# A change to a kernel

A Trainium2 kernel in raw Bass. Each change is traced through the code before it is run; then its result is given, and at the end why.

## The inputs

The reference program's inputs, by name, type and shape:

~~~text
x: float32 [32, 128, 128]
ctx_1024: float32 [32, 128, 128]
L0_xattn_Wq: float32 [128, 128]
L0_xattn_bq: float32 [128]
L0_xattn_Wk: float32 [128, 128]
L0_xattn_bk: float32 [128]
L0_xattn_Wv: float32 [128, 128]
L0_xattn_bv: float32 [128]
L0_xattn_Wo: float32 [128, 128]
L0_xattn_bo: float32 [128]
L0_ffn_conf_w: float32 [8, 128]
L0_ffn_conf_b: float32 [8]
L0_ffn_gate_w: float32 [8, 512, 128]
L0_ffn_up_w: float32 [8, 512, 128]
L0_ffn_down_w: float32 [8, 128, 512]
L0_ffn_wealth: float32 [8]
~~~

## The kernel

This version passes the check below. Parts that the changes do not touch are left out, as marked.

~~~python
from contextlib import ExitStack
import concourse.bass as bass
from concourse import mybir
ALU = mybir.AluOpType
ACT = mybir.ActivationFunctionType
AX_X = mybir.AxisListType.X
F32 = mybir.dt.float32
F16 = mybir.dt.float16
BF16 = mybir.dt.bfloat16
U32 = mybir.dt.uint32
I32 = mybir.dt.int32
P = 128
WSCALE = 64.0
EPS = 1e-5
def attention_moe_kernel(nc, x_tok, ctx_t, qk_pack, vo_pack, w_pack, out_tok):
    L, NB, D = x_tok.shape
    E, _, I3 = w_pack.shape
    I = I3 // 3
    H, HD = 16, D // 16
    UB = 4
    UNITS = NB // UB
    UT = UB * L
    CH = 64
    NCH = UB * L // CH
    RG = 4
    RJ = 2 * RG
    SPAN = L + CH
    IC = I // P
    HC = IC // 2
    TOP = 2
    NT = NB * L
    TB = 2
    TT = TB * P
    REGION = NT + TT
    ROW = D + 2
    BLOCKS = (NT * TOP + E * (P - 1)) // P
# ... lines 37 to 42 stand in the diff
    with ExitStack() as ctx:
        def sb(name, shape, dt=F32):
            return ctx.enter_context(nc.sbuf_tensor(name, shape, dt))
        def sem(name):
            return ctx.enter_context(nc.semaphore(name))
        ident = sb("ident", [P, P])
# ... lines 49 to 51 left out
        ones = sb("ones", [P, P])
# ... lines 53 to 60 left out
        Wv_s, Wo_s, bv_b, bo_b = (vo_s[:, k * P:(k + 1) * P] for k in range(4))
        confT, cb_b, wealth_b = (vo_s[:, 4 * P + k * E:4 * P + (k + 1) * E] for k in range(3))
# ... lines 63 to 81 left out
        oT = sb("oT", [P, UT])
# ... lines 83 to 88 left out
        x2hat = [sb(f"x2hat{i}", [P, UB, P]) for i in range(2)]
        x2T = sb("x2T", [P, UT])
        conf = sb("conf", [P, UB, E])
        conf_e = sb("conf_e", [P, UB, E])
# ... lines 93 to 101 left out
        before = sb("before", [P, E], BF16)
        earlier = sb("earlier", [P, P], BF16)
        ones_b = sb("ones_b", [P, P], BF16)
        region = sb("region", [P, E])
        rank = sb("rank", [P, UB, E])
        place = sb("place", [P, TOP, UB, E])
        rows_to = [sb(f"rows_to{i}", [P, TOP, UB], U32) for i in range(2)]
        pair_id = sb("pair_id", [P, UB, TOP], U32)
        unit_ids = sb("unit_ids", [P, UB, TOP], U32)
        unit_start = sb("unit_start", [P, UB, TOP], U32)
        token_rows = [sb(f"token_rows{i}", [P, UB, TOP, ROW]) for i in range(2)]
# ... lines 113 to 119 stand in the diff
        seg = sb("seg", [1, SEGS])
        seg_to = sb("seg_to", [1, SEGS])
        seg_base = sb("seg_base", [1, SEGS + 1])
        seg_step = sb("seg_step", [1, SEGS])
# ... lines 124 to 134 stand in the diff
        W = 3 * IC * P
        w_hi = sb("w_hi", [P, E * W], F16)
        w_lo = sb("w_lo", [P, E * W], F16)
        METAS = 8
# ... lines 139 to 150 left out
        by_expert = nc.dram_tensor("by_expert", (E * REGION + TT, ROW), F32, kind="Internal").ap()
        by_expert_halves = by_expert.bitcast(F16)
        by_token = nc.dram_tensor("by_token", (NT * TOP, D), F32, kind="Internal").ap()
        low_banks = [ctx.enter_context(nc.psum_tensor(f"bank{i}", [P, 512], F32)) for i in range(2)]
        scores4 = ctx.enter_context(nc.psum_tensor("scores4", [P, RG, 512], F32))
        high_banks = [ctx.enter_context(nc.psum_tensor(f"bank{i}", [P, 512], F32)) for i in range(6, 8)]
        bank = [b[:] for b in low_banks] + [scores4[:, r, :] for r in range(RG)] + [b[:] for b in high_banks]
# ... lines 158 to 189 left out
        x1_done = sem("x1_done")
# ... lines 191 to 197 left out
        x2T_copied = sem("x2T_copied")
# ... lines 199 to 204 left out
        lg_exp = sem("lg_exp")
        router = sem("router")
# ... lines 207 to 212 left out
        before_done = sem("before_done")
        rows_to_done = sem("rows_to_done")
        dispatched = [sem(f"dispatched{i}") for i in range(2)]
# ... lines 216 to 221 stand in the diff
        xgT_loaded = [sem(f"xgT_loaded{i}") for i in range(4)]
        meta_loaded = [sem(f"meta_loaded{i}") for i in range(METAS)]
        gate_ps = sem("gate_ps")
# ... lines 225 to 231 left out
        y_stored = [sem(f"y_stored{i}") for i in range(4)]
        y_loaded = [sem(f"y_loaded{i}") for i in range(UNITS)]
        sum_done = sem("sum_done")
# ... lines 235 to 244 stand in the diff
        def tiles(engine, step, ahead=0):
            for i in range(TILES + ahead):
                step(i, i % 4)
# ... lines 248 to 253 left out
        def stored_before(i):
            return 16 * TB * (i // 4) if not isinstance(i, int) else 16 * sum(size(j) for j in range(i % 4, i, 4))
        def meta_free(i):
            return 16 * sum(size(j) for j in range(i % 4, i - METAS + 1, 4))
        def at_least(i, n):
# ... lines 259 to 264 stand in the diff
            return isinstance(u, int) and u == UNITS - 1
        @block.sync
        def _(sp):
            def load_unit(u, par):
                if not (isinstance(u, int) and u < 2):
                    sp.wait_ge(x_loaded[par], 16 * ((u - par) // 2) if isinstance(u, int) else 16 * (u // 2))
                sp.dma_start(x_all[:, bass.ds(u * UB, UB), :], x_tok[:, bass.ds(u * UB, UB), :]).then_inc(x_loaded[par], 16)
# ... lines 272 to 280 left out
            sp.dma_start(qk_s[:], qk_pack).then_inc(qk_loaded, 16)
            sp.dma_start(vo_s[:], vo_pack).then_inc(const_loaded, 16)
# ... lines 283 to 285 left out
            for u in range(2, UNITS):
                load_unit(u, u % 2)
                load_w(u, u % 2)
# ... lines 289 to 301 stand in the diff
                if at_least(i, METAS):
                    sp.wait_ge(y_stored[k], meta_free(i))
                for rows in dispatched:
                    sp.wait_ge(rows, 16 * NB * TOP // 2)
                sp.dma_start_transpose(xgT[:, k, :, 0:size(i) * P], by_expert_halves[bass.ds(at, size(i) * P), 0:2 * D]).then_inc(xgT_loaded[k], 16)
                sp.dma_start(row_meta[:, i % METAS, 0:size(i)], by_expert[bass.ds(at, size(i) * P), D:D + 2].rearrange("(s p) r -> p s r", s=size(i))).then_inc(meta_loaded[i % METAS], 16)
            tiles(sp, load_tile)
            for k in range(4):
                sp.wait_ge(y_stored[k], 16 * sum(size(i) for i in range(k, TILES, 4)))
            back = by_token.rearrange("(u b t s) d -> u t b s d", u=UNITS, b=UB, s=TOP)
            for u in range(UNITS):
                sp.dma_start(y_back[u % 2][:, u // 2], back[u]).then_inc(y_loaded[u], 16)
            for u in range(UNITS):
                sp.wait_ge(out_done, u + 1)
# ... lines 316 to 318 left out
        def _(pool):
            n_made = [0]
            def made(ins):
                ins.then_inc(const_made, 1)
                n_made[0] += 1
                pool.wait_ge(const_made, n_made[0])
# ... lines 325 to 336 left out
            def tail_rows(u, par):
                pool.wait_ge(row_hi_done, u + 1)
                for s in range(TOP):
                    pool.tensor_tensor(row_halves[par][:, :, s, D:2 * D], x2hat[par][:], row_halves[par][:, :, s, 0:D], ALU.subtract).then_inc(row_lo_done, 1)
                if not first(u):
                    pool.wait_ge(id_next, u)
                pool.tensor_tensor(row_ids[par][:, :, :, D + 1], pair_id[:], unit_start[:], ALU.add).then_inc(row_id_done, 1)
            def dispatch(u, batches):
                if 0 in batches:
                    pool.wait_ge(row_lo_done, TOP * (u + 1))
                    pool.wait_ge(weights_done, TOP * (u + 1))
                    pool.wait_ge(rows_to_done, u + 1)
                    pool.wait_ge(row_id_done, u + 1)
                    pool.tensor_tensor(unit_start[:], unit_start[:], unit_ids[:], ALU.add).then_inc(id_next, 1)
                for b in batches:
                    for s in range(TOP):
                        pool.indirect_dma_start(by_expert, bass.IndirectOffsetOnAxis(ap=rows_to[u % 2][:, s, b:b + 1], axis=0),
                                                token_rows[u % 2][:, b, s, :], None).then_inc(dispatched[u % 2], 16)
# ... lines 355 to 372 left out
            for half in range(2):
                rows = slice(half * CH, half * CH + CH)
                made(pool.affine_select(causal[rows, :], causal[rows, :], [[1, CH]], ALU.is_ge, 0.0, base=0, channel_multiplier=-1))
            ones_h = ones[:, 0:H].rearrange("p (r j) -> p r j", r=RG)
            made(pool.affine_select(headsel[:], ones_h, [[-4 * HD, RG], [-HD, 4]], ALU.is_ge, 0.0, base=0, channel_multiplier=1))
            made(pool.affine_select(headsel[:], headsel[:], [[4 * HD, RG], [HD, 4]], ALU.is_ge, 0.0, base=HD - 1, channel_multiplier=-1))
            made(pool.iota(iota8[:], [[1, E]], base=0, channel_multiplier=0, allow_small_or_imprecise_dtypes=True))
            made(pool.memset(ones_b[:], 1.0))
# ... lines 381 to 387 stand in the diff
            made(pool.memset(seg_cols[:], float(3 * I)))
            made(pool.memset(seg_cols[:, E - 1:E], float(-(E - 1) * 3 * I)))
            made(pool.memset(cols_at[:, 0:1], 0))
            made(pool.memset(before[:], 0.0))
            made(pool.memset(unit_ids[:], TOP * UT))
            made(pool.memset(unit_start[:], 0))
            made(pool.memset(pad_row[:], 0.0))
# ... lines 395 to 411 stand in the diff
            def weights(u, par, m):
                act.wait_ge(w_loaded[par], 16 * (u // 2) + 16)
                act.activation(w_hi[:, bass.ds(u * (3 * I) + m * I, I)], w_raw[par][:, m, :], ACT.Copy, scale=WSCALE).then_inc(whi_done, 1)
            def norm(dst, u, rs, shift, done):
                for b in range(UB):
                    act.activation(dst[:, b, :], x_all[:, bass.ds(u * UB + b, 1), :].rearrange("p o d -> p (o d)"),
                                   ACT.Identity, bias=shift[:, b:b + 1], scale=rs[:, b:b + 1]).then_inc(done, 1)
# ... lines 419 to 423 left out
            def tail_norm(u, par):
                act.wait_ge(shift2_done, u + 1)
                if u >= 2:
                    act.wait_ge(row_lo_done, TOP * (u - 1))
                norm(x2hat[par], u, rstd2, shift2, x2hat_done)
# ... lines 429 to 431 left out
            def front_exp(u, m):
                ps, ready, bneg = ((bank[1], k_ps, bk_neg), (bank[0], q_ps, bq_neg))[m]
# ... lines 434 to 437 left out
            def front_keys(u, par, js):
# ... lines 439 to 441 left out
                for j in js:
                    act.activation(Kexp[par][:, :, j, :], kT[:].rearrange("p (c s) -> p c s", s=CH), ACT.Copy,
                                   scale=headmask[:, j:j + 1]).then_inc(kexp_done, 1)
            def off_scores(u, b):
                act.wait_ge(scores_ps, UB * u + b + 1)
                if b >= 2 or not first(u):
                    act.wait_ge(av_done, UB * u + b - 1)
                act.activation(Pm[:, b % 2, :, CH:L].rearrange("p (r j) t -> p r j t", r=RG),
# ... lines 450 to 456 stand in the diff
                    act.wait_ge(dispatched[par], 16 * UB * TOP * (u // 2))
# ... lines 458 to 464 stand in the diff
            def body(u, par):
                off_scores(u, 0)
# ... lines 467 to 492 left out
            act.wait_ge(const_dve, 5)
            front_exp(0, 0)
# ... lines 495 to 505 stand in the diff
                if at_least(i, 4):
                    act.wait_ge(y_stored[kk], stored_before(i))
                for s in range(size(i)):
                    act.activation(y_sb[:, kk, s, :], bank[6 + kk % 2][:, s * P:(s + 1) * P], ACT.Copy,
                                   scale=row_meta[:, i % METAS, s, 0:1]).then_inc(y_done, 1)
            def silu_of(i, q):
                step = blocks(i) + q
# ... lines 513 to 517 left out
            def high(i, k, q):
# ... lines 519 to 522 left out
                act.activation(hid_hi[:, k % 2, slot, :], hid[:, slot, :], ACT.Copy).then_inc(hi_done, 1)
            def tile_step(i, k):
                if before_end(i):
# ... lines 526 to 536 stand in the diff
        def _(dve):
            def stats(u, st, st_done):
                for b in range(UB):
                    dve.bn_stats(st[:, b, :], x_all[:, bass.ds(u * UB + b, 1), :].rearrange("p o d -> p (o d)")).then_inc(st_done, 1)
# ... lines 541 to 553 left out
            def tail_stats(u):
                dve.wait_ge(x1_done, u + 1)
                carry(2)
                stats(u, stats2, stats2_done)
            def tail_aggregate(u):
                dve.wait_ge(stats2_done, UB * (u + 1))
                carry(3)
                aggregate(mv2, stats2, mv2_done)
# ... lines 562 to 585 left out
            def mask_scores(u, b):
# ... lines 587 to 589 left out
                for at in (0, L):
                    dve.tensor_tensor(Pm[:, b % 2, :, at:at + CH].rearrange("p (r j) t -> p r j t", r=RG),
                                      score_groups[:, :, :, at:at + CH],
                                      causal[:].unsqueeze(1).unsqueeze(1).to_broadcast([P, RG, 2, CH]), ALU.mult).then_inc(diag_done, 1)
            def tail_o(u, par):
                dve.wait_ge(av_done, UB * (u + 1))
                dve.wait_ge(rz_done, u + 1)
                dve.tensor_tensor(oT[:], bank[6][:], Z[:], ALU.mult).then_inc(o_done, 1)
# ... lines 598 to 606 stand in the diff
                    step[0] = step[0] + 1
                    if wait:
                        dve.wait_ge(router, step[0])
                dve.wait_ge(lg_exp, u + 1)
                done(dve.tensor_scalar(conf[:], conf_e[:], 1.0, None, ALU.add))
                done(dve.reciprocal(conf_e[:], conf[:]))
                done(dve.tensor_tensor(bids[:], conf_e[:], wealth_b.unsqueeze(1).to_broadcast([P, UB, E]), ALU.mult))
                carry(4)
                for b in range(UB):
# ... lines 616 to 621 stand in the diff
                    done(dve.tensor_tensor(hot[:, s], iota8[:].unsqueeze(1).to_broadcast([P, UB, E]),
                                           topi[:, :, s:s + 1].to_broadcast([P, UB, E]), ALU.is_equal), wait=(s == 1))
                done(dve.tensor_tensor(chosen[:], hot[:, 0], hot[:, 1], ALU.add))
            def tail_weights(u):
                step = [ROUTER * u + 10]
                def done(ins):
                    ins.then_inc(router, 1)
                    step[0] = step[0] + 1
                    dve.wait_ge(router, step[0])
                dve.wait_ge(vexp_act, u + 1)
                done(dve.tensor_scalar(vdiff[:], vexp[:], 1.0, None, ALU.add))
                done(dve.reciprocal(wts[:], vdiff[:]))
                if u >= 2:
                    dve.wait_ge(dispatched[u % 2], 16 * UB * TOP * (u // 2))
                dve.tensor_scalar(token_rows[u % 2][:, :, 0, D], wts[:], 1.0 / WSCALE, None, ALU.mult).then_inc(weights_done, 1)
# ... lines 637 to 643 stand in the diff
                dve.tensor_tensor(place[:], hot[:], rank[:].unsqueeze(1).to_broadcast([P, TOP, UB, E]), ALU.mult).then_inc(placing, 1)
                dve.tensor_tensor(before[:], before[:], chosen_sum[:], ALU.add).then_inc(before_done, 1)
                dve.wait_ge(placing, 3 * u + 3)
                with nc.allow_low_precision(reason="a row's number is a whole number, exact in any of the types"):
                    dve.tensor_reduce(rows_to[u % 2][:], place[:], AX_X, ALU.add).then_inc(rows_to_done, 1)
            def weights(u, par, m):
# ... lines 650 to 663 stand in the diff
                    tail_aggregate(u - 1)
                if not last(u):
# ... lines 666 to 669 left out
                if not last(u):
                    elu_q(u + 1, 1 - par)
# ... lines 672 to 677 stand in the diff
                    tail_weights(u - 1)
                    tail_place(u - 1)
# ... lines 680 to 682 left out
            for b_c, b_n, b_1 in ((bk_c, bk_neg, bk_one), (bq_c, bq_neg, bq_one)):
                dve.tensor_scalar(b_n[:], b_c, -1.0, None, ALU.mult).then_inc(const_dve, 1)
# ... lines 685 to 688 left out
            dve.tensor_reduce(headmask[:], headsel[:].rearrange("p r j -> p j r"), AX_X, ALU.add).then_inc(const_dve, 1)
# ... lines 690 to 692 left out
            elu_k(0, 0)
            elu_q(0, 0)
# ... lines 695 to 737 stand in the diff
                dve.wait_ge(up_ps, step + 1)
                if at_least(i, 1):
                    dve.wait_ge(lo_done, step - 1)
                dve.scalar_tensor_tensor(hid[:, slot, :], bank[2 + slot], 1.0 / WSCALE, silu[:, slot, :],
                                         ALU.mult, ALU.mult).then_inc(hid_done, 1)
            def low(i, k, q):
                slot = half_slot(i, q)
                dve.wait_ge(hi_done, blocks(i) + q + 1)
                dve.tensor_tensor(hid_lo[:, k % 2, slot, :], hid[:, slot, :], hid_hi[:, k % 2, slot, :], ALU.subtract).then_inc(lo_done, 1)
            def tile_step(i, k):
# ... lines 748 to 755 stand in the diff
                xu = x_all[:, u * UB:(u + 1) * UB, :]
                dve.tensor_tensor(xu, xu, y_back[u % 2][:, u // 2, :, 0, :], ALU.add).then_inc(sum_done, 1)
                dve.wait_ge(sum_done, u + 1)
                dve.tensor_tensor(xu, xu, y_back[u % 2][:, u // 2, :, 1, :], ALU.add).then_inc(out_done, 1)
        @block.tensor
        def _(pe):
            def front_transpose_x(u):
                pe.wait_ge(xhat_done, UB * (u + 1))
                pe.wait_ge(vexp_done, 4 * u + 4)
                for b in range(UB):
                    ins = pe.transpose(bank[0][:, b * L:(b + 1) * L], xhat[:, b, :], ident[:])
# ... lines 767 to 773 left out
            def front_values(u, par, half):
# ... lines 775 to 777 left out
                for c in range(half * NCH // 2, (half + 1) * NCH // 2):
                    ps = bank[1 - half][:, (c % 4) * P:(c % 4 + 1) * P]
# ... lines 780 to 782 left out
            def scores(u, par, b):
# ... lines 784 to 788 left out
                for j in range(2):
                    for h in range(2):
                        c = 2 * b + h
                        at, n = (0, L) if h == 0 else (L, CH)
                        for r in range(RG):
                            rows = slice(32 * r, 32 * r + 32)
                            ins = pe.matmul(scores4[:, r, j * SPAN + at:j * SPAN + at + n], Kexp[par][rows, c, 2 * j:2 * j + 2, :],
                                            qT[par][rows, c * CH:c * CH + n], start=(j == 0 and h == 0), stop=True, skip_group_check=True)
                ins.then_inc(scores_ps, 1)
            def values(u, par, b):
# ... lines 799 to 803 left out
                for h in range(2):
                    c = 2 * b + h
                    at, n = (0, L) if h == 0 else (L, CH)
                    for j in range(2):
                        for r in range(RG):
                            ins = pe.matmul(bank[6][32 * r:32 * r + 32, c * CH:c * CH + n], Vexp[par][:, c, 2 * r:2 * r + 2, :].rearrange("p g k -> p (g k)")[:, 16 * j:16 * j + 32],
# ... lines 810 to 841 stand in the diff
                              chosen[:, b:b + 1, :].to_broadcast([P, UB - 1 - b, E]), start=False, stop=False, skip_group_check=True)
# ... lines 843 to 848 stand in the diff
                    front_project_k(u + 1, 1 - par)
                scores(u, par, 1)
# ... lines 851 to 880 left out
            front_values(1, 1, 1)
            scores(0, 0, 0)
# ... lines 883 to 894 stand in the diff
                per = IC // size(i)
                x_hi, x_lo = xgT[:, k, 0, 0:n], xgT[:, k, 1, 0:n]
                for q in range(size(i)):
# ... lines 898 to 900 left out
                    for m, ready in ((0, gate_ps), (1, up_ps)):
                        for c in range(per):
                            ps = bank[2 * m + slot][:, c * n:(c + 1) * n]
                            w = bass.ds(col + (m * I + (q * per + c) * P), P)
                            pe.matmul(ps, w_hi[:, w], x_hi, start=(c == 0), stop=False, skip_group_check=True)
                            pe.matmul(ps, w_hi[:, w], x_lo, start=False, stop=False, skip_group_check=True)
                            ins = pe.matmul(ps, w_lo[:, w], x_hi, start=False, stop=True, skip_group_check=True)
# ... lines 908 to 913 stand in the diff
                per = IC // size(i)
                for c in range(IC):
                    w = bass.ds(col + (2 * I + c * P), P)
                    slot = half_slot(i, c // per)
                    for s in range(size(i)):
                        ps = bank[6 + k % 2][:, s * P:(s + 1) * P]
# ... lines 920 to 922 left out
                        ins = pe.matmul(ps, hid_lo[:, k % 2, slot, h], w_hi[:, w], start=False, stop=(c == IC - 1), skip_group_check=True)
# ... lines 924 to 929 left out
            def tile_steps(i, n):
                cols = load_cols(i, n)
# ... lines 932 to 945 stand in the diff
    import numpy as _np
    import concourse.bacc as _bacc
# ... lines 948 to 952 left out
    def rows(name):
# ... lines 954 to 975 left out
~~~

## The check

Each version is built for the chip and then run in the instruction-level simulator with its race detector on. The run must end, and the outputs must be finite and agree with the reference within bounds. A version can fail by a data race, a semaphore race, a deadlock, NaN or inf, wrong values, a read of memory that it has not written, or a refusal by the build. The simulator fills memory that was never written with NaN and refuses most reads of bytes that still belong to an earlier tile.

## Change 1, to the kernel above

~~~diff
--- before.py
+++ after.py
@@ -37,6 +37,10 @@
     SINGLES = E + 1
     PAIRS = -(-(BLOCKS - SINGLES) // TB)
     TILES = PAIRS + SINGLES
+    FULL_UNITS = UNITS - 2
+    FULL = (FULL_UNITS * UT * TOP - E * (TT - 1)) // TT
+    LATER = TILES - FULL
+    LATER_PAIRS = PAIRS - FULL
     SEGS = 2 * E
     FAR = 4.0 * NT
     assert L == P and D == P and E == UNITS and HD == 8 and L == 2 * CH
@@ -113,7 +117,17 @@
         row_halves = [rows[:].rearrange("p b s r -> p (b s r)").bitcast(F16).rearrange("p (b s r) -> p b s r", b=UB, s=TOP) for rows in token_rows]
         row_ids = [rows[:].rearrange("p b s r -> p (b s r)").bitcast(U32).rearrange("p (b s r) -> p b s r", b=UB, s=TOP) for rows in token_rows]
         pad_row = sb("pad_row", [P, ROW])
-        count = sb("count", [1, E])
+        full_u = sb("full_u", [1, E], U32)
+        full = sb("full", [1, E])
+        full_to = sb("full_to", [1, E])
+        full_step = sb("full_step", [1, E])
+        full_no = sb("full_no", [1, FULL])
+        full_passed = sb("full_passed", [1, FULL, E])
+        full_rows = sb("full_rows", [1, FULL, E])
+        full_row = sb("full_row", [1, FULL])
+        full_col = sb("full_col", [1, FULL])
+        taken_to = sb("taken_to", [1, E + 1])
+        taken = sb("taken", [1, E])
         pad_at = sb("pad_at", [1, E], I32)
         blocks_u = sb("blocks_u", [1, E], U32)
         seg_u = sb("seg_u", [1, SEGS], U32)
@@ -124,11 +138,11 @@
         seg_cols = sb("seg_cols", [1, SEGS])
         single_no = sb("single_no", [1, SINGLES])
         single_from = sb("single_from", [1, 1])
-        block_at = sb("block_at", [1, TILES])
-        passed = sb("passed", [1, TILES, SEGS])
-        passed_by = sb("passed_by", [1, TILES, SEGS])
-        tile_row = sb("tile_row", [1, TILES])
-        tile_col = sb("tile_col", [1, TILES])
+        block_at = sb("block_at", [1, LATER])
+        passed = sb("passed", [1, LATER, SEGS])
+        passed_by = sb("passed_by", [1, LATER, SEGS])
+        tile_row = sb("tile_row", [1, LATER])
+        tile_col = sb("tile_col", [1, LATER])
         row_at = sb("row_at", [1, TILES], I32)
         cols_at = sb("cols_at", [1, 1 + TILES], I32)
         w_raw = [sb(f"w_raw{i}", [P, 3, I]) for i in range(2)]
@@ -216,6 +230,8 @@
         padded = sem("padded")
         count_ps = sem("count_ps")
         pad_at_done = sem("pad_at_done")
+        full_ps = sem("full_ps")
+        full_table = sem("full_table")
         table = sem("table")
         whi_done = sem("whi_done")
         wlo_done = sem("wlo_done")
@@ -235,10 +251,11 @@
         out_done = sem("out_done")
         stored = sem("stored")
         block = ctx.enter_context(nc.Block())
-        TABLE = 19
-        ROWS_AT = 16
+        FULL_TABLE = 11
+        TABLE = 22
+        ROWS_AT = 19
         N_EARLY = 10
-        N_MADE = 28
+        N_MADE = 30
         def units(engine, body):
             for u in range(UNITS):
                 body(u, u % 2)
@@ -259,6 +276,8 @@
             return not isinstance(i, int) or i >= n
         def before_end(i, n=TILES):
             return not isinstance(i, int) or i < n
+        def tail_bank(u):
+            return bank[4] if last(u) else bank[7]
         def first(u):
             return isinstance(u, int) and u == 0
         def last(u):
@@ -289,13 +308,23 @@
             sp.wait_ge(const_made, N_MADE)
             pad_rows = pad_row[:].unsqueeze(1).to_broadcast([P, TB, ROW])
             sp.dma_start(by_expert[E * REGION:E * REGION + TT, :].rearrange("(s p) r -> p s r", s=TB), pad_rows).then_inc(padded, 16)
-            sp.wait_ge(pad_at_done, 1)
-            for e in range(E):
-                at = sp.value_load(pad_at[0:1, e:e + 1], min_val=e * REGION, max_val=e * REGION + NT)
-                sp.dma_start(by_expert[bass.ds(at, TT), :].rearrange("(s p) r -> p s r", s=TB), pad_rows).then_inc(padded, 16)
-            sp.wait_ge(padded, 16 * (E + 1))
-            sp.wait_ge(table, ROWS_AT)
+            def pad():
+                sp.wait_ge(pad_at_done, 1)
+                for e in range(E):
+                    at = sp.value_load(pad_at[0:1, e:e + 1], min_val=e * REGION, max_val=e * REGION + NT)
+                    sp.dma_start(by_expert[bass.ds(at, TT), :].rearrange("(s p) r -> p s r", s=TB), pad_rows).then_inc(padded, 16)
             def load_tile(i, k):
+                if i == 0:
+                    sp.wait_ge(full_table, FULL_TABLE)
+                    for rows in dispatched:
+                        sp.wait_ge(rows, 16 * UB * TOP * FULL_UNITS // 2)
+                if i == FULL - 3:
+                    pad()
+                if i == FULL:
+                    sp.wait_ge(padded, 16 * (E + 1))
+                    sp.wait_ge(table, ROWS_AT)
+                    for rows in dispatched:
+                        sp.wait_ge(rows, 16 * NB * TOP // 2)
                 at = sp.value_load(row_at[0:1, bass.ds(i, 1)], min_val=0, max_val=E * REGION)
                 if at_least(i, 4):
                     sp.wait_ge(up_ps, blocks(i - 3))
@@ -381,7 +410,9 @@
             made(pool.affine_select(earlier[:], ones_b[:], [[1, P]], ALU.is_gt, 0.0, base=0, channel_multiplier=-1))
             made(pool.iota(region[:], [[REGION, E]], base=0, channel_multiplier=0, allow_small_or_imprecise_dtypes=True))
             made(pool.iota(pair_id[:], [[TOP * L, UB], [1, TOP]], base=0, channel_multiplier=TOP))
-            made(pool.iota(block_at[:, 0:PAIRS], [[TB, PAIRS]], base=0, channel_multiplier=0, allow_small_or_imprecise_dtypes=True))
+            made(pool.iota(full_no[:], [[TB, FULL]], base=0, channel_multiplier=0, allow_small_or_imprecise_dtypes=True))
+            made(pool.memset(taken_to[:], 0.0))
+            made(pool.iota(block_at[:, 0:LATER_PAIRS], [[TB, LATER_PAIRS]], base=0, channel_multiplier=0, allow_small_or_imprecise_dtypes=True))
             made(pool.iota(single_no[:], [[1, SINGLES]], base=0, channel_multiplier=0, allow_small_or_imprecise_dtypes=True))
             made(pool.iota(seg_base[:, 0:E], [[REGION, E]], base=0, channel_multiplier=0, allow_small_or_imprecise_dtypes=True))
             made(pool.memset(seg_base[:, SEGS:SEGS + 1], float(E * REGION)))
@@ -395,17 +426,19 @@
             made(pool.memset(pad_row[:, D + 1:D + 2], FAR))
             made(pool.tensor_copy(pad_row[:, D + 1:D + 2].bitcast(U32), pad_row[:, D + 1:D + 2]))
             units(pool, body)
-            dispatch(UNITS - 2, range(UB // 2))
+            dispatch(UNITS - 2, range(UB - 1))
             tail(UNITS - 1)
-            dispatch(UNITS - 2, range(UB // 2, UB))
-            tail_rows(UNITS - 1, (UNITS - 1) % 2)
-            dispatch(UNITS - 1, range(UB))
+            dispatch(UNITS - 2, range(UB - 1, UB))
             def tile_step(i, k):
                 pool.wait_ge(y_done, blocks(i + 1))
                 for s in range(size(i)):
                     pool.indirect_dma_start(by_token, bass.IndirectOffsetOnAxis(ap=row_number[:, i % METAS, s, 1:2], axis=0),
                                             y_sb[:, k, s, :], None, bounds_check=NT * TOP - 1,
                                             oob_is_err=False).then_inc(y_stored[k], 16)
+                if i == 3:
+                    tail_rows(UNITS - 1, (UNITS - 1) % 2)
+                if 5 <= i < 5 + UB:
+                    dispatch(UNITS - 1, [i - 5])
             tiles(pool, tile_step)
         @block.scalar
         def _(act):
@@ -450,7 +483,7 @@
                                score_groups[:, :, :, CH:L], ACT.Copy).then_inc(off_done, 1)
             def tail_x2(u, par):
                 act.wait_ge(x2T_ps, u + 1)
-                act.activation(x2T[:], bank[7][:], ACT.Copy).then_inc(x2T_copied, 1)
+                act.activation(x2T[:], tail_bank(u), ACT.Copy).then_inc(x2T_copied, 1)
             def tail_rows(u, par):
                 act.wait_ge(x2hat_done, UB * (u + 1))
                 if u >= 2:
@@ -458,7 +491,7 @@
                 act.activation(row_halves[par][:, :, :, 0:D], x2hat[par][:].unsqueeze(2).to_broadcast([P, UB, TOP, D]), ACT.Copy).then_inc(row_hi_done, 1)
             def tail_exp1(u):
                 act.wait_ge(lg_ps, u + 1)
-                act.activation(conf_e[:], bank[7][:, 0:UB * E].rearrange("p (b e) -> p b e", b=UB), ACT.Exp, scale=-1.0).then_inc(lg_exp, 1)
+                act.activation(conf_e[:], tail_bank(u)[:, 0:UB * E].rearrange("p (b e) -> p b e", b=UB), ACT.Exp, scale=-1.0).then_inc(lg_exp, 1)
             def tail_exp2(u):
                 act.wait_ge(vdiff_done, u + 1)
                 act.activation(vexp[:], vdiff[:], ACT.Exp).then_inc(vexp_act, 1)
@@ -495,11 +528,6 @@
             front_exp(0, 1)
             front_keys(0, 0, range(4))
             units(act, body)
-            tail_norm(UNITS - 1, (UNITS - 1) % 2)
-            tail_x2(UNITS - 1, (UNITS - 1) % 2)
-            tail_exp1(UNITS - 1)
-            tail_rows(UNITS - 1, (UNITS - 1) % 2)
-            tail_exp2(UNITS - 1)
             def results(i, kk):
                 act.wait_ge(y_ps, i + 1)
                 act.wait_ge(meta_loaded[i % METAS], 16 * (i // METAS) + 16)
@@ -526,11 +554,21 @@
                     silu_of(i, 0)
                     if size(i) == TB:
                         silu_of(i, 1)
+                        if i == 4:
+                            tail_exp1(UNITS - 1)
                         high(i, k, 0)
                 if at_least(i, 1):
                     results(i - 1, (k - 1) % 4)
                 if before_end(i):
                     high(i, k, size(i) - 1)
+                if i == 1:
+                    tail_norm(UNITS - 1, (UNITS - 1) % 2)
+                if i == 2:
+                    tail_x2(UNITS - 1, (UNITS - 1) % 2)
+                if i == 3:
+                    tail_rows(UNITS - 1, (UNITS - 1) % 2)
+                if i == 4:
+                    tail_exp2(UNITS - 1)
             act.activation(silu_warm[:], bq_one[:], ACT.Silu)
             tiles(act, tile_step, 1)
         @block.vector
@@ -598,9 +636,9 @@
             def tail_x1(u):
                 dve.wait_ge(ao_ps, u + 1)
                 xu = x_all[:, bass.ds(u * UB, UB), :]
-                dve.tensor_tensor(xu, bank[7][:].rearrange("p (b d) -> p b d", b=UB), xu, ALU.add).then_inc(x1_done, 1)
+                dve.tensor_tensor(xu, tail_bank(u).rearrange("p (b d) -> p b d", b=UB), xu, ALU.add).then_inc(x1_done, 1)
             ROUTER = 12
-            def tail_choose(u):
+            def tail_bids(u):
                 step = [ROUTER * u]
                 def done(ins, wait=True):
                     ins.then_inc(router, 1)
@@ -616,6 +654,13 @@
                     dve.max(top[:, b, :], bids[:, b, :]).then_inc(top_done, 1)
                 dve.wait_ge(top_done, UB * (u + 1))
                 dve.tensor_tensor(vdiff[:], top[:, :, 1], top[:, :, 0], ALU.subtract).then_inc(vdiff_done, 1)
+            def tail_choose(u):
+                step = [ROUTER * u + 3]
+                def done(ins, wait=True):
+                    ins.then_inc(router, 1)
+                    step[0] = step[0] + 1
+                    if wait:
+                        dve.wait_ge(router, step[0])
                 for b in range(UB):
                     done(dve.max_index(topi[:, b, :], top[:, b, :], bids[:, b, :]), wait=(b == UB - 1))
                 for s in range(TOP):
@@ -637,7 +682,7 @@
                 dve.scalar_tensor_tensor(token_rows[u % 2][:, :, 1, D], wts[:], 1.0 / WSCALE, vexp[:], ALU.mult, ALU.mult).then_inc(weights_done, 1)
             def tail_place(u):
                 dve.wait_ge(rank_ps, u + 1)
-                dve.tensor_tensor(rank[:], bank[7][:, 64:64 + UB * E].rearrange("p (b e) -> p b e", b=UB),
+                dve.tensor_tensor(rank[:], tail_bank(u)[:, 64:64 + UB * E].rearrange("p (b e) -> p b e", b=UB),
                                   region[:].unsqueeze(1).to_broadcast([P, UB, E]), ALU.add).then_inc(placing, 1)
                 dve.tensor_reduce(chosen_sum[:], chosen[:].rearrange("p b e -> p e b"), AX_X, ALU.add).then_inc(placing, 1)
                 dve.wait_ge(placing, 3 * u + 2)
@@ -650,14 +695,78 @@
                 dve.wait_ge(whi_done, 3 * u + m + 1)
                 cols = bass.ds(u * (3 * I) + m * I, I)
                 dve.scalar_tensor_tensor(w_lo[:, cols], w_raw[par][:, m, :], WSCALE, w_hi[:, cols], ALU.mult, ALU.subtract).then_inc(wlo_done, 1)
+            n_full = [0]
+            def full_entry(ins):
+                ins.then_inc(full_table, 1)
+                n_full[0] += 1
+                dve.wait_ge(full_table, n_full[0])
+            row_bits = P.bit_length() - 1
+            def full_segments():
+                dve.wait_ge(full_ps, 1)
+                full_entry(dve.tensor_copy(full_u[:], bank[0][0:1, 0:E]))
+                full_entry(dve.tensor_scalar(full_u[:], full_u[:], row_bits + 1, 1, ALU.logical_shift_right, ALU.logical_shift_left))
+                full_entry(dve.tensor_copy(full[:], full_u[:]))
+                full_entry(dve.tensor_tensor_scan(full_to[:], ones[0:1, 0:E], full[:], 0.0, ALU.mult, ALU.add))
+                full_entry(dve.tensor_scalar(full_step[:], full[:], float(-P), float(REGION), ALU.mult, ALU.add))
+            def full_tiles():
+                each_full = [1, FULL, E]
+                full_entry(dve.tensor_tensor(full_passed[:], full_no[:].unsqueeze(2).to_broadcast(each_full), full_to[:].unsqueeze(1).to_broadcast(each_full), ALU.is_ge))
+                full_entry(dve.tensor_tensor(full_rows[:], full_passed[:], full_step[:].unsqueeze(1).to_broadcast(each_full), ALU.mult))
+                full_entry(dve.tensor_reduce(full_row[:], full_rows[:], AX_X, ALU.add))
+                full_entry(dve.scalar_tensor_tensor(row_at[:, 0:FULL], full_no[:], float(P), full_row[:], ALU.mult, ALU.add))
+                full_entry(dve.tensor_reduce(full_col[:], full_passed[:], AX_X, ALU.add))
+                full_entry(dve.tensor_scalar(cols_at[:, 1:1 + FULL], full_col[:], float(3 * I), None, ALU.mult))
+                assert n_full[0] == FULL_TABLE, n_full[0]
+            n_table = [0]
+            def entry(ins):
+                ins.then_inc(table, 1)
+                n_table[0] += 1
+                dve.wait_ge(table, n_table[0])
+            def each(of_seg):
+                return of_seg[:].unsqueeze(1).to_broadcast([1, LATER, SEGS])
+            def table_taken():
+                entry(dve.tensor_scalar(taken_to[:, 1:1 + E], full_to[:], float(TB * FULL), None, ALU.min))
+                entry(dve.tensor_tensor(taken[:], taken_to[:, 1:1 + E], taken_to[:, 0:E], ALU.subtract))
+                entry(dve.scalar_tensor_tensor(seg_base[:, 0:E], taken[:], float(P), seg_base[:, 0:E], ALU.mult, ALU.add))
+            def table_segments():
+                dve.wait_ge(count_ps, 1)
+                entry(dve.tensor_scalar(blocks_u[:], tail_bank(UNITS - 1)[0:1, 96:96 + E], float(P - 1), None, ALU.add))
+                dve.tensor_tensor(pad_at[:], tail_bank(UNITS - 1)[0:1, 96:96 + E], region[0:1, :], ALU.add).then_inc(pad_at_done, 1)
+                entry(dve.tensor_scalar(seg_u[:, 0:E], blocks_u[:], row_bits + 1, 1, ALU.logical_shift_right, ALU.logical_shift_left))
+                entry(dve.tensor_scalar(seg_u[:, E:SEGS], blocks_u[:], row_bits, 1, ALU.logical_shift_right, ALU.bitwise_and))
+                entry(dve.tensor_copy(seg[:], seg_u[:]))
+                entry(dve.tensor_tensor(seg[:, 0:E], seg[:, 0:E], taken[:], ALU.subtract))
+            def table_steps():
+                entry(dve.tensor_tensor_scan(seg_to[:], ones[0:1, 0:SEGS], seg[:], 0.0, ALU.mult, ALU.add))
+                entry(dve.scalar_tensor_tensor(seg_base[:, E:SEGS], seg[:, 0:E], float(P), seg_base[:, 0:E], ALU.mult, ALU.add))
+                entry(dve.tensor_tensor(seg_step[:], seg_base[:, 1:SEGS + 1], seg_base[:, 0:SEGS], ALU.subtract))
+                entry(dve.scalar_tensor_tensor(seg_step[:], seg[:], float(-P), seg_step[:], ALU.mult, ALU.add))
+                entry(dve.tensor_scalar(single_from[:], seg_to[:, E - 1:E], float(TB * LATER_PAIRS), None, ALU.min))
+                entry(dve.tensor_tensor(block_at[:, LATER_PAIRS:LATER], single_no[:], single_from[:].to_broadcast([1, SINGLES]), ALU.add))
+            def table_rows():
+                entry(dve.tensor_tensor(passed[:], block_at[:].unsqueeze(2).to_broadcast([1, LATER, SEGS]), each(seg_to), ALU.is_ge))
+                entry(dve.tensor_tensor(passed_by[:], passed[:], each(seg_step), ALU.mult))
+                entry(dve.tensor_reduce(tile_row[:], passed_by[:], AX_X, ALU.add))
+                entry(dve.scalar_tensor_tensor(tile_row[:], block_at[:], float(P), tile_row[:], ALU.mult, ALU.add))
+            def table_columns():
+                entry(dve.tensor_scalar(row_at[:, FULL:TILES], tile_row[:], seg_base[:, 0:1], float(E * REGION), ALU.add, ALU.min))
+                assert n_table[0] == ROWS_AT, n_table[0]
+                entry(dve.tensor_tensor(passed_by[:], passed[:], each(seg_cols), ALU.mult))
+                entry(dve.tensor_reduce(tile_col[:], passed_by[:], AX_X, ALU.add))
+                entry(dve.tensor_scalar(cols_at[:, 1 + FULL:1 + TILES], tile_col[:], float((E - 1) * 3 * I), None, ALU.min))
+                assert n_table[0] == TABLE, n_table[0]
             def body(u, par):
                 if not first(u):
                     tail_o(u - 1, 1 - par)
+                if last(u):
+                    full_segments()
                 if not last(u):
                     front_stats(u + 1, 1 - par)
                     front_aggregate(u + 1)
                     front_v(u + 1, 1 - par)
                 mask_scores(u, 0)
+                if last(u):
+                    full_tiles()
                 if not first(u):
                     tail_x1(u - 1)
                     tail_stats(u - 1)
@@ -672,6 +781,7 @@
                 for m in range(3):
                     weights(u, par, m)
                 if not first(u):
+                    tail_bids(u - 1)
                     tail_choose(u - 1)
                 mask_scores(u, 3)
                 if not first(u):
@@ -695,43 +805,6 @@
             dve.wait_ge(const_made, N_MADE)
             units(dve, body)
             tail_o(UNITS - 1, (UNITS - 1) % 2)
-            tail_x1(UNITS - 1)
-            tail_stats(UNITS - 1)
-            tail_aggregate(UNITS - 1)
-            tail_choose(UNITS - 1)
-            tail_weights(UNITS - 1)
-            tail_place(UNITS - 1)
-            n_table = [0]
-            def entry(ins):
-                ins.then_inc(table, 1)
-                n_table[0] += 1
-                dve.wait_ge(table, n_table[0])
-            dve.wait_ge(count_ps, 1)
-            entry(dve.tensor_copy(count[:], bank[7][0:1, 96:96 + E]))
-            dve.tensor_tensor(pad_at[:], count[:], region[0:1, :], ALU.add).then_inc(pad_at_done, 1)
-            entry(dve.tensor_scalar(blocks_u[:], count[:], float(P - 1), None, ALU.add))
-            row_bits = P.bit_length() - 1
-            entry(dve.tensor_scalar(seg_u[:, 0:E], blocks_u[:], row_bits + 1, 1, ALU.logical_shift_right, ALU.logical_shift_left))
-            entry(dve.tensor_scalar(seg_u[:, E:SEGS], blocks_u[:], row_bits, 1, ALU.logical_shift_right, ALU.bitwise_and))
-            entry(dve.tensor_copy(seg[:], seg_u[:]))
-            entry(dve.tensor_tensor_scan(seg_to[:], ones[0:1, 0:SEGS], seg[:], 0.0, ALU.mult, ALU.add))
-            entry(dve.scalar_tensor_tensor(seg_base[:, E:SEGS], seg[:, 0:E], float(P), seg_base[:, 0:E], ALU.mult, ALU.add))
-            entry(dve.tensor_tensor(seg_step[:], seg_base[:, 1:SEGS + 1], seg_base[:, 0:SEGS], ALU.subtract))
-            entry(dve.scalar_tensor_tensor(seg_step[:], seg[:], float(-P), seg_step[:], ALU.mult, ALU.add))
-            entry(dve.tensor_scalar(single_from[:], seg_to[:, E - 1:E], float(TB * PAIRS), None, ALU.min))
-            entry(dve.tensor_tensor(block_at[:, PAIRS:TILES], single_no[:], single_from[:].to_broadcast([1, SINGLES]), ALU.add))
-            def each(of_seg):
-                return of_seg[:].unsqueeze(1).to_broadcast([1, TILES, SEGS])
-            entry(dve.tensor_tensor(passed[:], block_at[:].unsqueeze(2).to_broadcast([1, TILES, SEGS]), each(seg_to), ALU.is_ge))
-            entry(dve.tensor_tensor(passed_by[:], passed[:], each(seg_step), ALU.mult))
-            entry(dve.tensor_reduce(tile_row[:], passed_by[:], AX_X, ALU.add))
-            entry(dve.scalar_tensor_tensor(tile_row[:], block_at[:], float(P), tile_row[:], ALU.mult, ALU.add))
-            entry(dve.tensor_scalar(row_at[:], tile_row[:], float(E * REGION), None, ALU.min))
-            assert n_table[0] == ROWS_AT
-            entry(dve.tensor_tensor(passed_by[:], passed[:], each(seg_cols), ALU.mult))
-            entry(dve.tensor_reduce(tile_col[:], passed_by[:], AX_X, ALU.add))
-            entry(dve.tensor_scalar(cols_at[:, 1:1 + TILES], tile_col[:], float((E - 1) * 3 * I), None, ALU.min))
-            assert n_table[0] == TABLE, n_table[0]
             def hidden(i, k, q):
                 step, slot = blocks(i) + q, half_slot(i, q)
                 dve.wait_ge(silu_done, step + 1)
@@ -748,8 +821,30 @@
                 hidden(i, k, 0)
                 if size(i) == TB:
                     hidden(i, k, 1)
+                if i == 0:
+                    tail_x1(UNITS - 1)
                 for q in range(size(i)):
                     low(i, k, q)
+                    if i == 4 and q == 0:
+                        tail_bids(UNITS - 1)
+                if i == 0:
+                    tail_stats(UNITS - 1)
+                    tail_aggregate(UNITS - 1)
+                if i == 1:
+                    table_taken()
+                if i == 4:
+                    tail_choose(UNITS - 1)
+                if i == 6:
+                    tail_weights(UNITS - 1)
+                    tail_place(UNITS - 1)
+                if i == 8:
+                    table_segments()
+                if i == 9:
+                    table_steps()
+                if i == 10:
+                    table_rows()
+                if i == 11:
+                    table_columns()
             tiles(dve, tile_step)
             for u in range(UNITS):
                 dve.wait_ge(y_loaded[u], 16)
@@ -810,32 +905,35 @@
                                             Pm[:, b % 2, 2 * r + j, at:at + n],
                                             start=(b == 0 and h == 0 and j == 0), stop=(h == 1 and j == 1), skip_group_check=True)
                 ins.then_inc(av_done, 1)
+            def full_count():
+                pe.wait_ge(before_done, FULL_UNITS)
+                pe.matmul(bank[0][:, 0:E], ones_b[:], before[:], start=True, stop=True).then_inc(full_ps, 1)
             def tail_out(u):
                 if not first(u):
                     pe.wait_ge(rows_to_done, u)
-                pe.matmul(bank[7].rearrange("p (b d) -> p b d", b=UB), ones[0:1, :], bo_b[0:1, :].unsqueeze(1).to_broadcast([1, UB, P]),
+                pe.matmul(tail_bank(u).rearrange("p (b d) -> p b d", b=UB), ones[0:1, :], bo_b[0:1, :].unsqueeze(1).to_broadcast([1, UB, P]),
                           start=True, stop=False, skip_group_check=True)
                 pe.wait_ge(o_done, u + 1)
                 for b in range(UB):
-                    ins = pe.matmul(bank[7][:, b * P:(b + 1) * P], oT[:, b * L:(b + 1) * L], Wo_s, start=False, stop=True, skip_group_check=True)
+                    ins = pe.matmul(tail_bank(u)[:, b * P:(b + 1) * P], oT[:, b * L:(b + 1) * L], Wo_s, start=False, stop=True, skip_group_check=True)
                 ins.then_inc(ao_ps, 1)
             def tail_x2(u, par):
                 pe.wait_ge(x2hat_done, UB * (u + 1))
                 for b in range(UB):
-                    ins = pe.transpose(bank[7][:, b * L:(b + 1) * L], x2hat[par][:, b, :], ident[:])
+                    ins = pe.transpose(tail_bank(u)[:, b * L:(b + 1) * L], x2hat[par][:, b, :], ident[:])
                 ins.then_inc(x2T_ps, 1)
             def tail_logits(u):
                 pe.wait_ge(x2T_copied, u + 1)
-                pe.matmul(bank[7][:, 0:UB * E].rearrange("p (b e) -> p b e", b=UB), ones[0:1, :], cb_b[0:1, :].unsqueeze(1).to_broadcast([1, UB, E]),
+                pe.matmul(tail_bank(u)[:, 0:UB * E].rearrange("p (b e) -> p b e", b=UB), ones[0:1, :], cb_b[0:1, :].unsqueeze(1).to_broadcast([1, UB, E]),
                           start=True, stop=False, skip_group_check=True)
                 for b in range(UB):
-                    ins = pe.matmul(bank[7][:, b * E:(b + 1) * E], x2T[:, b * L:(b + 1) * L], confT, start=False, stop=True, skip_group_check=True)
+                    ins = pe.matmul(tail_bank(u)[:, b * E:(b + 1) * E], x2T[:, b * L:(b + 1) * L], confT, start=False, stop=True, skip_group_check=True)
                 ins.then_inc(lg_ps, 1)
             def tail_rank(u):
                 pe.wait_ge(router, 12 * u + 10)
                 if not first(u):
                     pe.wait_ge(before_done, u)
-                ps = bank[7][:, 64:64 + UB * E]
+                ps = tail_bank(u)[:, 64:64 + UB * E]
                 pe.matmul(ps, earlier[:], chosen[:].rearrange("p b e -> p (b e)"), start=True, stop=False, skip_group_check=True)
                 for b in range(UB - 1):
                     pe.matmul(ps[:, (b + 1) * E:].rearrange("p (n e) -> p n e", e=E), ones_b[:],
@@ -843,6 +941,8 @@
                 pe.matmul(ps.rearrange("p (b e) -> p b e", b=UB), ones_b[:], before[:].unsqueeze(1).to_broadcast([P, UB, E]),
                           start=False, stop=True, skip_group_check=True).then_inc(rank_ps, 1)
             def body(u, par):
+                if last(u):
+                    full_count()
                 if not first(u):
                     tail_out(u - 1)
                 if not last(u):
@@ -883,12 +983,9 @@
             pe.wait_ge(const_dve, 5)
             pe.wait_ge(const_made, N_MADE)
             units(pe, body)
-            tail_out(UNITS - 1)
-            tail_x2(UNITS - 1, (UNITS - 1) % 2)
-            tail_logits(UNITS - 1)
-            tail_rank(UNITS - 1)
-            pe.wait_ge(before_done, UNITS)
-            pe.matmul(bank[7][:, 96:96 + E], ones_b[:], before[:], start=True, stop=True).then_inc(count_ps, 1)
+            def all_count():
+                pe.wait_ge(before_done, UNITS)
+                pe.matmul(tail_bank(UNITS - 1)[:, 96:96 + E], ones_b[:], before[:], start=True, stop=True).then_inc(count_ps, 1)
             def gate_up(i, k, col):
                 pe.wait_ge(xgT_loaded[k], 16 * (i // 4) + 16)
                 n = size(i) * P
@@ -908,6 +1005,8 @@
                         ins.then_inc(ready, 1)
             def down(i, k, col):
                 pe.wait_ge(lo_done, blocks(i + 1))
+                if i == 1:
+                    pe.wait_ge(rows_to_done, UNITS - 1)
                 if at_least(i, 2):
                     pe.wait_ge(y_done, blocks(i - 1))
                 n = size(i) * P
@@ -932,14 +1031,27 @@
                 for j in range(n):
                     k = j % 4
                     gate_up(i + j, k, cols[1 + j])
+                    if i + j == 0:
+                        tail_out(UNITS - 1)
+                    if i + j == 6:
+                        tail_rank(UNITS - 1)
                     if at_least(i + j, 1):
                         down(i + j - 1, (k - 1) % 4, cols[j])
+                    if i + j == 2:
+                        tail_x2(UNITS - 1, (UNITS - 1) % 2)
+                    if i + j == 3:
+                        tail_logits(UNITS - 1)
+                    if i + j == 7:
+                        all_count()
                 return cols[n]
             TURN = 8
+            assert FULL % TURN == 0
             pe.wait_ge(wlo_done, 3 * E)
-            pe.wait_ge(table, TABLE)
+            pe.wait_ge(full_table, FULL_TABLE)
             col = None
             for i in range(0, TILES, TURN):
+                if i == FULL:
+                    pe.wait_ge(table, TABLE)
                 col = tile_steps(i, min(TURN, TILES - i))
             down(TILES - 1, (TILES - 1) % 4, col)
 def kernel(**inputs):
~~~

### Trace

1. Hunks in order.
- Constants FULL_UNITS, FULL, LATER, LATER_PAIRS.
- SBUF: `count` leaves; the `full_*`, `taken_to` and `taken` rows arrive; the table rows shrink to LATER.
- Semaphores `full_ps`, `full_table`; TABLE 22, ROWS_AT 19, N_MADE 30.
- `tail_bank`: bank 4 for the last unit, else bank 7.
- SP: pads move to tile 13, and the waits split between tiles 0 and 16.
- Pool: two more constants; the last unit's `tail_rows` at tile 3, its dispatches at tiles 5..8.
- ACT: last tail spread over tiles 1..4.
- DVE: `tail_choose` split, early table in the last body, later table in tiles 1, 8..11.
- PE: `full_count` into bank 0; the last tail inside `tile_steps`; `all_count` at 7; new waits.

2. Numbers. Eight units give NB=32, NT=4096. BLOCKS=(8192+1016)//128=71; SINGLES=9; PAIRS=31; TILES=40. FULL=(6144-2040)//256=16, LATER=24, LATER_PAIRS=15. `assert FULL % TURN == 0` holds. Made instructions: `full_no` and `taken_to` add two, so 30 is right. SBUF: the shrunken `passed` pair frees 2048 bytes, while the new `full_passed` and `full_rows` take 1024 plus small rows.

3. Does bank 4 collide with the tiles? Gate and up use `bank[2 * m + slot]`: m=0 gives banks 0,1 and m=1 gives 2,3. `hidden` reads `bank[2 + slot]`. Down uses 6 and 7. Banks 4 and 5 are left, so bank 4 is free during tiles.

4. Are the earlier users of these banks finished when `gate_up(0)` writes them, now that PE no longer waits for the whole tail? Bank 0: DVE reads the count, then raises `full_table`; PE waits for 11. Banks 2..5 held unit 7's scores; their readers make Pm, which PE's `values` for b=3 consumes before the tiles. The exact waits of `values` are left out, but av_done and Pm depend on them. Bank 6: `tail_o(7)` raises o_done 8, awaited by `tail_out(7)` ahead of `down(0)`. Bank 7: `down(1)` has `pe.wait_ge(rows_to_done, UNITS - 1)`, raised after `tail_place(6)` read it. Each bank has its edge.

5. `full_count` overwrites bank 0 at the start of the last body. It waits before_done 6, raised by `tail_place(5)` late in DVE body 6, after `elu_q(7)`, the consumer of the last q projection. The details of `elu_q` are left out. Its operand `before` changes next in `tail_place(6)`, which waits rank_ps 7; that matmul follows `full_count` on PE, and the Trainium skill's TensorE page says matmuls complete in program order. So the count covers units 0..5 exactly.

6. Early table arithmetic. `full_u` = (n>>8)<<1, so whole pairs in blocks. Entries: 5 in segments, 6 in tiles, 11 = FULL_TABLE. With tile j at block 2j, passed segments add REGION-128*full, and 256j is added: for expert e the row is e*REGION+128*(2j-full_to[e-1]). Pairs total at least ceil(4104/256)=17, so all 16 tiles are whole. Columns are the passed count times 3I. Correct.

7. Later table. `taken_to` has 9 entries, entry 0 memset; clipping at 32 gives taken blocks per expert. Bases rise by 128*taken, `seg` falls by taken. Entry counts: 3, 5 (8), 6 (14), 4 (18), 1 (19 = ROWS_AT), 3 (22 = TABLE). Steps are base differences, so the first base must be added: `tile_row[:], seg_base[:, 0:1], float(E * REGION), ALU.add, ALU.min` does so. `block_at` fills 0..14 by iota and 15..23 from `single_no`. Sizes agree: pairs are tiles 0..30, and 31-16=15.

8. Do table writes race with register loads? DVE writes `row_at[:, 16:40]` and `cols_at[:, 17:41]`. SP reads row_at below 16 until its wait of table 19. PE's groups at 0 and 8 need columns entries 0..16; `load_cols` itself is left out. At 16 PE waits TABLE. Disjoint.

9. Data in DRAM. Tile 0 waits 16*4*2*6//2=384 on each `dispatched`. Could unit 6 or 7 fill that count before unit 4 or 5 finishes? Dispatch(6) needs weights_done 14, whose DVE producer waits dispatched[0] at 384; unit 7 does likewise on dispatched[1]. The 384 can only be units 0..5. Full tiles read rows below those counts; later dispatches and pads write above. Tile 16 waits dispatched 512 each and padded 144. Pads start at region+total, beyond unit 7's rows.

10. Deadlock trace, tile 0: PE `gate_up(0)`, `tail_out(7)`; DVE `hidden`, `tail_x1`, `low`, stats, aggregate. `tail_x1` needs ao_ps 8, issued without needing it. Pool's `tail(7)` body is left out; even if it waits for mv2_done, tile 0 needs nothing from Pool after the dispatches of unit 5. Tile 1: ACT `results(0)`, then `tail_norm`, with row_lo_done 12 met. Tile 2: PE `down(1)`, `tail_x2`; ACT `results(1)`, copy. Tile 3: PE `tail_logits` after the copy; ACT `tail_rows`.

11. Tile 4: ACT does both silus, `tail_exp1`, `high(4,0)`, `results(3)`, `high(4,1)`, `tail_exp2`. DVE does `low(4,0)`, `tail_bids`, `low(4,1)`, `tail_choose`. vdiff_done comes in `tail_bids`, before `low(4,1)`; no cycle. Router: 3 in bids, 4+2+1 in choose give 84+10=94, which PE awaits at tile 6. DVE at tile 6 waits rank_ps 8, which PE issues before `down(5)`. PE `all_count` at 7 follows `down(6)`, whose lo_done precedes DVE's tail at 6. DVE tile 8 gets count_ps issued before `gate_up(8)`.

12. Pool at tile 3 needs row_hi_done 8 from ACT tile 3 and id_next 7 from dispatch(6). At tile 5 it blocks until DVE tile 6; ACT `results(5)` needs only the stores of tile 1, already issued. SP at 13 blocks for pad_at_done from DVE tile 8, with loads 0..12 already issued. All progress.

13. Bank 4 within the tail: x1 is read before x2hat can exist, x2T copied before the logits, lg_exp precedes router 94 before rank, and before_done 8 follows the read of rank. The count sits at columns 96..103, past rank's 64..95. `blocks_u` and `pad_at` each take one PSUM input, on DVE, which is legal.

14. Weighing: no fault appears in the printed lines. The riskiest new access is PE's write of banks 0..3 while the last tail is open; `pe.wait_ge(full_table, FULL_TABLE)` closes bank 0, and the Pm dependency of `values` closes 2 and 3. Remaining doubt lies in left-out Pool tail and carry lines. The forecast is a pass.

Verdict before the run: it passes the check (chance of passing: 83 in 100).

### Result

The version deadlocked.

~~~text
DeadlockException: Deadlock detected!
simulate(): machine quiescent with 13 timeline(s) still parked — deadlock:
  Core 0: PE waits for SP, SP waits for PL, PL waits for DVE, DVE waits for ACT, ACT waits for PE.
  Core 0: PE is stuck at I-11967 (FusedRegOps, just before kernel.py:1002): xgT_loaded0 (Sem169) is 0 and must be >= 16. SP I-122 (DmaTransposeAnt, kernel.py:335) would add 16, but comes 2 instructions after I-117, where SP is stuck; 9 more instructions would add to it.
  Core 0: SP is stuck at I-117 (EventSemaphore, just before kernel.py:335): dispatched0 (Sem159) is 480 and must be >= 512. PL I-1648 (DMACopy, kernel.py:382) would add 16, but comes 5 instructions after I-1640, wher
~~~

## Trying a fix

SP is parked just before line 335, the transpose of tile 0. `dispatched0` is 480 and must be 512, which is `16 * NB * TOP // 2` with NB=32. The change's new wait for tile 0 asks only 16*4*2*6//2=384. But the old pair `for rows in dispatched:` / `sp.wait_ge(rows, 16 * NB * TOP // 2)` still stands unconditionally before `sp.dma_start_transpose`. Units 0, 2 and 4 give 384 and three batches of unit 6 give 96, hence 480. The fourth follows Pool's `tail(UNITS - 1)`, which likely waits for statistics that DVE now makes in tile 0. DVE waits for ACT, ACT for PE, and PE for `xgT_loaded0`. The message is cut at Pool's line. Tile loads below FULL must not wait for units 6 and 7. The full wait already stands under `if i == FULL:`, so the old pair has to go.

~~~diff
--- before.py
+++ after.py
@@ -331,6 +331,4 @@
                 if at_least(i, METAS):
                     sp.wait_ge(y_stored[k], meta_free(i))
-                for rows in dispatched:
-                    sp.wait_ge(rows, 16 * NB * TOP // 2)
                 sp.dma_start_transpose(xgT[:, k, :, 0:size(i) * P], by_expert_halves[bass.ds(at, size(i) * P), 0:2 * D]).then_inc(xgT_loaded[k], 16)
                 sp.dma_start(row_meta[:, i % METAS, 0:size(i)], by_expert[bass.ds(at, size(i) * P), D:D + 2].rearrange("(s p) r -> p s r", s=size(i))).then_inc(meta_loaded[i % METAS], 16)
~~~

Tile 0 then needs 384 on each semaphore, which units 0 to 5 supply without the last tail, so PE, ACT and DVE can run and release Pool. Tiles from 16 on keep the 512 wait in SP program order. The new exposure is that early loads overlap later dispatches and pads in `by_expert`; their rows are disjoint by the counts, but the race detector meets this overlap for the first time. Left-out Pool and `load_cols` lines are the remaining doubt. A pass is likely. Chance of passing: 80 in 100.

The patched version passed the check.

The run confirms that the old pair alone held tile 0: with it removed, the waits at `if i == 0:` and `if i == FULL:` pass the check; the patched version was not run on a chip. It cures the fault and gives up nothing of the change: loads below FULL may overlap the last dispatches and the pads. That Pool's `tail(UNITS - 1)` waits for tile 0's statistics stays a guess at left-out lines.

## Why change 1 failed

A wait cannot need an increment that itself follows the wait. The rule comes from the code. In the earlier kernel `dispatch(UNITS - 1, range(UB))` stood ahead of `tiles(pool, tile_step)`, and the last tail on PE, ACT and DVE ahead of their tiles, so no dispatch depended on a tile and the full count was met before any load. After the change, unit 7 is dispatched in Pool's `tile_step`, behind `pool.wait_ge(y_done, blocks(i + 1))` of tiles 5 to 8. So the full count on `dispatched1` was out of reach as well, whatever the left-out Pool lines do. A chip would hang too: this is the unsatisfiable set of waits that the Trainium skill's page on debugging hangs names (not run).

The trace in hindsight. Step 9 went wrong. It gave tile 0 only "16*4*2*6//2=384 on each `dispatched`", reading the added lines alone. The printed kernel has the 512 wait in `load_tile` after `sp.wait_ge(y_stored[k], meta_free(i))`, and no `-` line removes it. Step 1 had already misread this with "the waits split between tiles 0 and 16": smaller dispatch waits were added and the old one stayed.

Step 10 built on this with "tile 0 needs nothing from Pool after the dispatches of unit 5", and step 12 with "loads 0..12 already issued" and "All progress"; all three are false of the failing version. Putting the old wait beside `if 5 <= i < 5 + UB` in Pool's `tile_step` shows a cycle without any unseen line: tile 0's load waits for dispatches that need results of tiles 5 to 8. Step 11's order within the tiles is not reached, and step 14's "no fault appears in the printed lines" falls with step 9. The table arithmetic of steps 6 and 7 and the disjoint rows of step 9 agree with the pass of the patched version.

To carry over. When a change adds earlier, smaller waits and moves the producers behind the consumer, read the whole consuming function, unchanged lines included, and check that no old full-count wait is left ahead of work that its own producers now wait for.
